# A change to a kernel

A Trainium2 kernel in raw Bass. Each change is traced through the code before it is run; then its result is given, and at the end why.

## The inputs

The reference program's inputs, by name, type and shape:

~~~text
x: float32 [64, 64, 512]
itok_B_0_6: int32 [64]
itok_B_1_198: int32 [64]
cond_1: float32 [64, 1]
itok_B_0_7: int32 [64]
L0_cond_W: float32 [512, 512]
L0_cond_A: float32 [8, 16, 512]
L0_cond_Bm: float32 [8, 512, 16]
L0_cond_scalings: float32 [8]
L1_cond_weights: float32 [200, 64, 64]
L2_cond_Wq: float32 [512, 512]
L2_cond_Wk: float32 [512, 512]
L2_cond_Wv: float32 [512, 512]
L2_cond_Wo: float32 [512, 512]
L3_cond_weights: float32 [8, 64, 64]
~~~

## The kernel

This version passes the check below. Parts that the changes do not touch are left out, as marked.

~~~python
import math
from contextlib import ExitStack
import concourse.bass as bass
from concourse import mybir
F32 = mybir.dt.float32
F32R = mybir.dt.float32r
I32 = mybir.dt.int32
ALU = mybir.AluOpType
ACT = mybir.ActivationFunctionType
AX = mybir.AxisListType
P = 128
SEQS, S, D = 64, 64, 512
NC = D // P
TILES = 2
PT = TILES * P
PAIRS = SEQS * S // PT
PSEQ = PT // S
SEQT = P // S
HEADS, HD = 16, 32
JG = P // HD
HG = 2
ADAPTERS, RANK = 8, 16
MASKED = -1.0e30
BETA_MAX = 4.0
BANK = 512
# ... lines 26 to 40 stand in the diff
        def sem(name):
            return ctx.enter_context(nc.semaphore(name))
# ... lines 43 to 49 stand in the diff
        scal_rows = sb("scal_rows", [P, 1])
        own_rows = sb("own_rows", [PSEQ * RANK, PSEQ])
        own_half = sb("own_half", [PSEQ * RANK, SEQT])
# ... lines 53 to 65 left out
        w_hi = sb("w_hi", [P, NW, NC, D], F32R)
        w_lo = sb("w_lo", [P, NW, NC, D], F32R)
# ... lines 68 to 74 left out
        a_sel = sb("a_sel", [P, NC, PSEQ * RANK])
        b_sel = sb("b_sel", [3 * SEQT * RANK, TILES, D], F32R)
        xa_low = sb("xa_low", [PSEQ * RANK, P])
        xa_sum = sb("xa_sum", [PSEQ * RANK, P])
        xa = sb("xa", [PSEQ * RANK, P])
# ... lines 80 to 88 stand in the diff
        qT = qkT[:, 0]
        kT = qkT[:, 1]
        v = sb("v", [P, TILES, D])
        probs = sb("probs", [P, HG, HEADS * S])
        row_max = sb("row_max", [P, HG, HEADS])
# ... lines 94 to 96 left out
        attnT_hi = sb("attnT_hi", [P, NC, PT], F32R)
        attnT_lo = sb("attnT_lo", [P, NC, PT], F32R)
# ... lines 99 to 103 left out
        w3_in = sb("w3_in", [P, TILES, S])
# ... lines 105 to 121 left out
        bank = [banks[:, b * BANK:(b + 1) * BANK] for b in range(8)]
# ... lines 123 to 144 left out
        w3_loaded = sem("w3_loaded")
# ... lines 146 to 163 left out
        av_mm = sem("av_mm")
# ... lines 165 to 172 left out
        xa_summed = sem("xa_summed")
        xa_scaled = sem("xa_scaled")
        xa_hi_done = sem("xa_hi_done")
        xa_hi_placed = sem("xa_hi_placed")
        xa_lo_placed = sem("xa_lo_placed")
        x0_copied_act = sem("x0_copied_act")
# ... lines 179 to 185 stand in the diff
        k_copied_dve = sem("k_copied_dve")
        q_scaled = sem("q_scaled")
        v_copied = sem("v_copied")
# ... lines 189 to 191 left out
        exp_done = sem("exp_done")
        sum_done = sem("sum_done")
        inv_done = sem("inv_done")
# ... lines 195 to 202 stand in the diff
        y_copied_dve = sem("y_copied_dve")
        w1_ready = sem("w1_ready")
        w3_ready = sem("w3_ready")
        GROUP_A, GROUP_B = 4, 5
        GROUPS_OF = {W0: range(0, 4), WK: range(6, 10), WQ: range(10, 14), WV: range(14, 18), WO: range(18, 22)}
# ... lines 208 to 218 left out
        def key_columns(m, t, r):
            at = (m // 2 * TILES + t) * P + r * S
            return slice(at, at + S)
        def own_tokens(t, r):
            return slice(t * P + r * S, t * P + (r + 1) * S)
# ... lines 224 to 230 stand in the diff
            return ap.rearrange("q (p c) -> q c p", c=NC)
        def in_chunks(ap):
            return ap.rearrange("p (c n) -> p c n", n=P)
        def after(i, n):
            return not isinstance(i, int) or 0 <= i + n < PAIRS
        def out_banks(i):
            return OUT if after(i, 1) else MIX
        def last_attn(ap, t, r):
            return ap.rearrange("p m (t b s) -> p m t b s", t=TILES, b=SEQT)[:, :, t, r]
        def last_attn_bank(t, r):
            return bank[SC[TILES * t + r]][:, 0:PT].rearrange("p (m s) -> p m s", m=NC)
# ... lines 242 to 244 left out
        def in_steps(engine, step):
# ... lines 246 to 248 left out
            for i in range(LAST_ALIKE + 1, PAIRS):
                step(i)
        @block.sync
        def _(sp):
            sp.sem_inc(y_stored, 1)
# ... lines 254 to 261 stand in the diff
            def gather_b(at):
                for n in range(PSEQ):
                    t, b = divmod(n, SEQT)
                    for k, part in enumerate((0, 0, 1)):
                        row = (k * SEQT + b) * RANK
                        sp.dma_start(b_sel[row:row + RANK, t, :].bitcast(F32),
                                     b_parts[part, bass.ds(at[n] * RANK, RANK), :]).then_inc(b_loaded, 16)
            def load_x(i):
                for g in range(JG):
# ... lines 271 to 276 stand in the diff
                sp.dma_start(out_v[i] if isinstance(i, int)
                             else out_v[bass.ds(i, 1)].rearrange("a p t d -> (a p) t d"), y).then_inc(y_stored, 16)
            sp.dma_start(idx0_row[:], idx0.rearrange("(a n) -> a n", a=1)).then_inc(idx0_loaded, 16)
            sp.dma_start(scal_row[:], scal.rearrange("(a n) -> a n", a=1)).then_inc(scal_loaded, 16)
            sp.dma_start(cond_row[:], cond.rearrange("n a -> a n")).then_inc(cond_loaded, 16)
            sp.dma_start(a_nat, A.rearrange("n r d -> (n r) d")).then_inc(a_loaded, 16)
            sp.dma_start(idx1_row[:], idx1.rearrange("(a n) -> a n", a=1)).then_inc(w1_loaded, 16)
            sp.dma_start(idx3_row[:], idx3.rearrange("(a n) -> a n", a=1)).then_inc(w3_loaded, 16)
            sp.wait_ge(w1_loaded, 16)
# ... lines 286 to 296 left out
            def gather_w1(i):
                at = pair_indices(idx1_row, w1.shape[0], i)
                sp.wait_ge(w1_ready, i)
                gather(w1_in, w1, at, w1_loaded, False)
            def turned_in(i):
                sp.wait_ge(x_turned, i - 1)
                load_x(i)
            def gather_own_b(i):
                at = pair_indices(idx0_row, ADAPTERS, i)
                sp.wait_ge(x0_mm, TILES * i)
# ... lines 307 to 326 stand in the diff
                if t == 1:
                    sp.wait_ge(y_copied_dve, PAIRS)
                sp.dma_start(out_v[PAIRS - 1][:, t, :], y[:, t, :]).then_inc(y_stored, 16)
            sp.wait_ge(y_stored, 1 + 16 * (PAIRS + 1))
        @block.tensor
        def _(pe):
# ... lines 333 to 347 left out
            def turn_part(k, dc):
                if dc == 0:
                    if k == W0:
                        pe.wait_ge(diag_added, 1)
                    else:
                        pe.wait_ge(w_loaded[k], 16)
                turn(GROUPS_OF[k][dc], pieces_of(k, dc))
# ... lines 355 to 361 left out
            def spread_rows():
# ... lines 363 to 365 left out
                at = 0
# ... lines 367 to 378 left out
            def first_adapters_up():
                pe.wait_ge(turned_lo, GROUP_B + 1)
                pe.wait_ge(xa_first_split, 1)
                for t in range(TILES):
                    for xa_part, b_part in ((xa_first_hi, b_hi), (xa_first_hi, b_lo), (xa_first_lo, b_hi)):
# ... lines 384 to 395 stand in the diff
                last.then_inc(xa_mm, 1)
            def layer0_part(t, c):
                nc.tensor.matmul(bank[MIX[t]][:], xT_hi[:, c, tok(t)], w_hi[:, W0, c, :],
                                 start=(c == 0), stop=False)
                nc.tensor.matmul(bank[MIX[t]][:], xT_hi[:, c, tok(t)], w_lo[:, W0, c, :],
# ... lines 401 to 403 left out
            def layer0(i):
                pe.wait_ge(xT_split, i)
                for t in range(TILES):
                    for c in range(NC):
                        layer0_part(t, c)
                    adapters_up(i, t)
# ... lines 410 to 421 left out
            def layer1_ready(i):
                pe.wait_ge(w1_ready, i + 1)
                pe.wait_ge(x0_copied_act, i + 1)
                pe.wait_ge(x0_copied_dve, i + 1)
            def layer1():
                mix(x0, w1_own, MIX, x1_mm)
            def turn_x1(i, t, pieces):
                for c in pieces:
                    last = nc.tensor.transpose(bank[X1T[t]][:, c * P:(c + 1) * P],
                                               x1[:, t, c * P:(c + 1) * P], ident[:])
                if pieces[-1] == NC - 1:
                    last.then_inc(x1T_mm, 1)
# ... lines 434 to 445 left out
            def key_part(i, m):
                last = project_T(WK, MIX, m, split=TILES * (i + 1) if m == 0 else None)
                if m % 2 == 1:
                    last.then_inc(k_mm, 1)
            def query_part(m):
                last = project_T(WQ, Q, m)
# ... lines 452 to 462 stand in the diff
                        nc.tensor.matmul(bank[OUT[t]][:], x1T_hi[:, c, tok(t)], w_lo[:, WV, c, :],
                                         start=False, stop=False)
                        last = nc.tensor.matmul(bank[OUT[t]][:], x1T_lo[:, c, tok(t)], w_hi[:, WV, c, :],
                                                start=False, stop=(c == NC - 1))
                    last.then_inc(v_mm, 1)
            def scores(i):
                for mm, k_copied in enumerate((k_copied_act, k_copied_dve)):
                    pe.wait_ge(k_copied, i + 1)
                    pe.wait_ge(q_scaled, 2 * i + mm + 1)
                    for t in range(TILES):
                        for r in range(SEQT):
                            for h in range(2):
                                for j in range(JG):
                                    m, rows = 2 * mm + h, slice(j * HD, (j + 1) * HD)
# ... lines 477 to 480 left out
            def turn_probs(i, g, pieces):
                for at in pieces:
                    n, c = divmod(at, NC)
                    last = nc.tensor.transpose(bank[SC[2 * g + n]][:, c * P:(c + 1) * P],
                                               probs[:, g, at * P:(at + 1) * P], ident[:])
                    if at % NC == NC - 1:
                        last.then_inc(pT_mm, 1)
            def pT_copied(i, groups):
                pe.wait_ge(pT_copied_act, HG * i + groups)
                pe.wait_ge(pT_copied_dve, HG * i + groups)
            def attend():
                for t in range(TILES):
                    for m in range(NC):
                        for r in range(SEQT):
                            for j in range(JG):
                                at = j % 2 * BANK + (m // 2 * TILES + t) * P + m % 2 * S
# ... lines 497 to 501 left out
            def attend_last():
                for t in range(TILES):
                    for m in range(NC):
                        for r in range(SEQT):
                            for j in range(JG):
                                at = j % 2 * BANK + (m // 2 * TILES + t) * P + m % 2 * S
                                head = (JG * m + j) * HD
                                last = nc.tensor.matmul(
                                    last_attn_bank(t, r)[j * HD:(j + 1) * HD, m, :], v[half(r), t, head:head + HD],
                                    probsT[half(r), j // 2, at:at + S], start=True, stop=True)
                    last.then_inc(av_mm, 1)
# ... lines 513 to 521 stand in the diff
                    nc.tensor.matmul(at[:], attnT_hi[:, c, tok(t)], w_lo[:, WO, c, :], start=False, stop=False)
                if not after(i, 1):
                    pe.wait_ge(attn_split, SEQT * (i + t + 1))
                elif t == 0:
                    pe.wait_ge(attn_split, SEQT * (i + 1))
# ... lines 527 to 530 left out
            def layer3_ready(i):
                pe.wait_ge(w3_ready, i + 1)
                pe.wait_ge(x2_added, TILES * (i + 1))
            def layer3(i):
                mix(x2, w3_own, out_banks(i), y_mm)
# ... lines 536 to 597 stand in the diff
            spread_rows()
            for c in range(NC):
# ... lines 600 to 632 left out
            for m in range(NC):
                key_part(0, m)
                if m == 0:
                    pe.wait_ge(tables_done, PSEQ)
                else:
                    turn_part(WV, m)
            pe.wait_ge(turned_lo, GROUPS_OF[WQ][-1] + 1)
            for m in range(NC):
                if m == 2:
# ... lines 642 to 647 stand in the diff
            for t in range(TILES):
                layer2_out(PAIRS - 1, t)
            pe.wait_ge(w3_ready, PAIRS)
            pe.wait_ge(x2_added, TILES * (PAIRS - 1) + 1)
# ... lines 652 to 654 left out
            pe.wait_ge(x2_added, TILES * PAIRS)
            pe.wait_ge(y_copied_act, PAIRS - 1)
# ... lines 657 to 662 left out
        def _(act):
            def copy(dst, src):
                return nc.scalar.activation(dst, src, ACT.Copy)
# ... lines 666 to 671 left out
            def take_hi(g, dst, src=None):
                act.wait_ge(turned, g + 1)
                copy(dst, bank_of_group(g) if src is None else src).then_inc(turned_hi, 1)
            def x_hi(i):
                act.wait_ge(x_turned, i)
                if not (isinstance(i, int) and i == 1):
                    act.wait_ge(x0_mm, TILES * i)
                copy(xT_hi[:], xT[:]).then_inc(xT_hi_done, 1)
            def select_a(i):
                if not (isinstance(i, int) and i == 0):
                    act.wait_ge(xa_mm, i)
                for n in range(PSEQ):
                    at = act.value_load(idx0_row[0:1, bass.ds(i * PSEQ + n, 1)], min_val=0, max_val=ADAPTERS - 1)
                    last = copy(a_sel[:, :, n * RANK:(n + 1) * RANK], a_all[:, :, bass.ds(at * RANK, RANK)])
                last.then_inc(a_ready, 1)
            def xa_low_part(i):
                act.wait_ge(xa_mm, i + 1)
                copy(xa_low[:], bank[DOWN][half(1), 0:P]).then_inc(xa_low_done, 1)
            def xa_hi_part(i):
# ... lines 691 to 696 left out
                for t in range(TILES):
                    for part in (0, 2):
                        last = copy(xa_parts[part * n:(part + 1) * n, t, :], xa_hi[t * n:(t + 1) * n, :])
                last.then_inc(xa_hi_placed, 1)
            def x0_copy(i):
                act.wait_ge(x0_mm, TILES * i + 1)
# ... lines 703 to 709 stand in the diff
                for t in range(TILES):
                    act.wait_ge(x1T_mm, TILES * i + t + 1)
                    copy(x1T_hi[:, :, tok(t)], in_chunks(bank[X1T[t]])).then_inc(x1_hi_done, 1)
            def copy_k(i):
                act.wait_ge(k_mm, 2 * i + 1)
                copy(kT[:, 0:2, :], bank[MIX[0]].rearrange("p (m n) -> p m n", n=PT)).then_inc(k_copied_act, 1)
            def copy_v(i, t):
                act.wait_ge(v_mm, TILES * i + t + 1)
                copy(v[:, t, :], bank[OUT[t]]).then_inc(v_copied, 1)
# ... lines 719 to 721 left out
            def copy_pT(i, g):
                act.wait_ge(pT_mm, 2 * (HG * i + g) + 2)
                copy(probsT[:, g, BANK:2 * BANK], bank[SC[2 * g + 1]]).then_inc(pT_copied_act, 1)
            def copy_y(i):
                act.wait_ge(y_stored, 1 + 16 * i)
                act.wait_ge(y_mm, TILES * SEQT * i + SEQT)
                copy(y[:, 0, :], bank[out_banks(i)[0]]).then_inc(y_copied_act, 1)
            def step(i):
                prev, nxt, nxt2 = after(i, -1), after(i, 1), after(i, 2)
                if nxt2:
                    select_a(i + 2)
# ... lines 733 to 769 stand in the diff
            for t in range(TILES):
                act.wait_ge(xT_mm, t + 1)
                copy(xT_hi[:, :, tok(t)], in_chunks(bank[SC[t]])).then_inc(first_hi_done, 1)
            load_w(WK, Wk)
            for t in range(TILES):
                act.wait_ge(first_lo_done, t + 1)
                copy(xT[:, :, tok(t)], in_chunks(bank[SC[t]])).then_inc(first_copied, 1)
# ... lines 777 to 815 left out
        def _(dve):
            def copy(dst, src):
                return nc.vector.tensor_copy(dst, src)
            def rest(dst, whole, hi):
                return nc.vector.tensor_tensor(dst, whole, hi.bitcast(F32), ALU.subtract)
            def take_lo(g, dst, hi, src=None):
                dve.wait_ge(turned_hi, g + 1)
                rest(dst, bank_of_group(g) if src is None else src, hi).then_inc(turned_lo, 1)
            def turn_x(i):
                dve.wait_ge(x_loaded, 16 * JG * i)
                dve.wait_ge(xa_mm, i)
                nc.vector.transpose(xT[:].rearrange("p c (b j) -> p b c j", j=SQ),
                                    x_in[:].rearrange("p b (e c) -> p b c e", c=NC)).then_inc(x_turned, 1)
            def x_lo(i):
                dve.wait_ge(xT_hi_done, i)
                rest(xT_lo[:], xT[:], xT_hi[:]).then_inc(xT_split, 1)
            def sum_xa(i):
                dve.wait_ge(xa_low_done, i)
                nc.vector.tensor_tensor(xa_sum[:], bank[DOWN][half(0), 0:P], xa_low[:], ALU.add)\
                    .then_inc(xa_summed, 1)
            def scale_xa(i):
                dve.wait_ge(xa_summed, i)
                nc.vector.tensor_tensor(
                    xa[:].rearrange("p (b s) -> p b s", s=S), xa_sum[:].rearrange("p (b s) -> p b s", s=S),
                    own_half[:].unsqueeze(2).to_broadcast([PSEQ * RANK, SEQT, S]), ALU.mult).then_inc(xa_scaled, 1)
            def xa_lo_part(i):
# ... lines 842 to 845 left out
                for t in range(TILES):
                    rows = slice(t * n, (t + 1) * n)
                    last = rest(xa_parts[n:2 * n, t, :], xa[rows, :], xa_hi[rows, :])
                last.then_inc(xa_lo_placed, 1)
            def x0_copy(i):
                dve.wait_ge(x0_mm, TILES * (i + 1))
# ... lines 852 to 858 stand in the diff
                for t in range(TILES):
                    dve.wait_ge(x1_hi_done, TILES * i + t + 1)
                    rest(x1T_lo[:, :, tok(t)], in_chunks(bank[X1T[t]]), x1T_hi[:, :, tok(t)]).then_inc(x1_split, 1)
            def copy_k(i):
                dve.wait_ge(k_mm, 2 * (i + 1))
                copy(kT[:, 2:4, :], bank[MIX[1]].rearrange("p (m n) -> p m n", n=PT)).then_inc(k_copied_dve, 1)
            def scale_q(i):
# ... lines 866 to 881 left out
            def sums(i, g):
                dve.wait_ge(exp_done, HG * i + g + 1)
                nc.vector.tensor_reduce(row_sum[:, g, :], heads(probs[:, g, :]), AX.X, ALU.add).then_inc(sum_done, 1)
                dve.wait_ge(sum_done, HG * i + g + 1)
                nc.vector.reciprocal(row_inv[:, g, :], row_sum[:, g, :]).then_inc(inv_done, 1)
                if g == 1:
                    dve.wait_ge(inv_done, HG * i + g + 1)
                    nc.vector.tensor_tensor(heads(probs[:, g, :]), heads(probs[:, g, :]),
                                            row_inv[:, g, :].unsqueeze(2).to_broadcast([P, HEADS, S]),
                                            ALU.mult).then_inc(probs_done[g], 1)
            def copy_y(i):
                dve.wait_ge(y_stored, 1 + 16 * i)
# ... lines 894 to 900 stand in the diff
                dve.wait_ge(pT_mm, 2 * (HG * i + g) + 1)
                copy(probsT[:, g, 0:BANK], bank[SC[2 * g]]).then_inc(pT_copied_dve, 1)
            def step(i):
                prev, nxt, nxt2 = after(i, -1), after(i, 1), after(i, 2)
                for g in range(HG):
# ... lines 906 to 956 stand in the diff
            dve.wait_ge(idx0_loaded, 16)
            copy(idx0_first[:], idx0_row[:, 0:PSEQ]).then_inc(idx0_cast, 1)
            for t in range(TILES):
                dve.wait_ge(first_hi_done, t + 1)
                rest(xT_lo[:, :, tok(t)], in_chunks(bank[SC[t]]), xT_hi[:, :, tok(t)]).then_inc(first_lo_done, 1)
# ... lines 962 to 1025 left out
        def _(pool):
# ... lines 1027 to 1029 left out
            def build_w1(i):
                if not (isinstance(i, int) and i == 0):
                    pool.wait_ge(x1_mm, TILES * SEQT * i)
                pool.wait_ge(w1_loaded, 16 * (1 + PSEQ) + 16 * PSEQ * i)
                add_identity(w1_own, w1_in).then_inc(w1_ready, 1)
            def build_w3(i):
                if not (isinstance(i, int) and i == 0):
                    pool.wait_ge(y_mm, TILES * SEQT * i)
                pool.wait_ge(w3_loaded, 16 * (1 + PSEQ) + 16 * PSEQ * i)
                add_identity(w3_own, w3_in).then_inc(w3_ready, 1)
# ... lines 1040 to 1064 stand in the diff
            nc.gpsimd.memset(own_rows[:], 1.0).then_inc(consts_step, 1)
            pool.wait_ge(ident_step, 1)
# ... lines 1067 to 1071 left out
            nc.gpsimd.affine_select(out=own_rows[:], in_=own_rows[:], compare_op=ALU.is_ge, fill=0.0, base=0,
                                    pattern=[[-RANK, PSEQ]], channel_multiplier=1).then_inc(consts_step, 1)
# ... lines 1074 to 1118 left out
~~~

## The check

Each version is built for the chip and then run in the instruction-level simulator with its race detector on. The run must end, and the outputs must be finite and agree with the reference within bounds. A version can fail by a data race, a semaphore race, a deadlock, NaN or inf, wrong values, a read of memory that it has not written, or a refusal by the build. The simulator fills memory that was never written with NaN and refuses most reads of bytes that still belong to an earlier tile.

## Change 1, to the kernel above

~~~diff
--- before.py
+++ after.py
@@ -26,15 +26,16 @@
 NW = 5
 W0, WQ, WK, WV, WO = range(NW)
 OUT, MIX, SC = (0, 1), (2, 3), (4, 5, 6, 7)
-X1T, Q = SC[0:2], (OUT[0], MIX[0])
+X1T, Q, AT = SC[0:2], (OUT[0], MIX[0]), (OUT[1], MIX[1])
 SQ = 32
 BLOCKS = PT // SQ
-DOWN = OUT[1]
+DOWN = MIX[1]
 def cond_resid_kernel(nc, x, idx0, idx1, cond, idx3, W, A, Bm, scal, w1, Wq, Wk, Wv, Wo, w3, out):
     x_v = x.rearrange("(i t b) s d -> i (b s) t d", t=TILES, b=SEQT)
     x_blocks = x.rearrange("(i q) (h j) (g n) -> i g j (q h) n", q=PSEQ, j=SQ, g=JG)
     out_v = out.rearrange("(i t b) s d -> i (b s) t d", t=TILES, b=SEQT)
     b_parts = nc.dram_tensor("b_parts", [2, ADAPTERS * RANK, D], F32, kind="Internal").ap()
+    x1_rows = nc.dram_tensor("x1_rows", [PAIRS, TILES, P, D], F32, kind="Internal").ap()
     with ExitStack() as ctx:
         def sb(name, shape, dt=F32):
             return ctx.enter_context(nc.sbuf_tensor(name, shape, dt))
@@ -43,7 +44,6 @@
         ctx.enter_context(nc.allow_non_contiguous_dma(reason="a few small tables are loaded once"))
         ident = sb("ident", [P, P])
         own = sb("own", [P, S])
-        zero = sb("zero", [P, TILES])
         mask = sb("mask", [P, S])
         block_mask = sb("block_mask", [P, P])
         idx0_row = sb("idx0_row", [1, SEQS], I32)
@@ -80,9 +80,8 @@
         xa_hi = sb("xa_hi", [PSEQ * RANK, P], F32R)
         xa_parts = sb("xa_parts", [3 * SEQT * RANK, TILES, P], F32R)
         x0 = sb("x0", [P, TILES, D])
-        x1_both = sb("x1_both", [P, 2, TILES, D])
-        x1 = x1_both[:, 0]
-        x1_kept = x1_both[:, 1]
+        x1 = sb("x1", [P, TILES, D])
+        x1_kept = sb("x1_kept", [P, TILES, D])
         x1T_hi = sb("x1T_hi", [P, NC, PT], F32R)
         x1T_lo = sb("x1T_lo", [P, NC, PT], F32R)
         qkT = sb("qkT", [P, 2, NC, PT])
@@ -179,7 +178,8 @@
         x0_copied_dve = sem("x0_copied_dve")
         x1_copied_act = sem("x1_copied_act")
         x1_copied_dve = sem("x1_copied_dve")
-        x1_kept_done = sem("x1_kept_done")
+        x1_stored = sem("x1_stored")
+        x1_kept_loaded = sem("x1_kept_loaded")
         x1_hi_done = sem("x1_hi_done")
         x1_split = sem("x1_split")
         k_copied_act = sem("k_copied_act")
@@ -195,8 +195,8 @@
         probs_done = [sem(f"probs_done{g}") for g in range(HG)]
         pT_copied_act = sem("pT_copied_act")
         pT_copied_dve = sem("pT_copied_dve")
-        attn_hi_done_act = sem("attn_hi_done_act")
-        attn_hi_done_dve = sem("attn_hi_done_dve")
+        attn_hi_done = sem("attn_hi_done")
+        last_hi_done = sem("last_hi_done")
         attn_split = sem("attn_split")
         x2_added = sem("x2_added")
         y_copied_act = sem("y_copied_act")
@@ -224,7 +224,7 @@
         def attn_of(ap, r):
             return ap.rearrange("p m (t b s) -> p b m t s", t=TILES, b=SEQT)[:, r]
         def attn_bank(r):
-            return bank[OUT[r]].rearrange("p (m t s) -> p m t s", m=NC, t=TILES)
+            return bank[AT[r]].rearrange("p (m t s) -> p m t s", m=NC, t=TILES)
         def every_fourth(ap, c):
             return ap.rearrange("q (p c) -> q c p", c=NC)[:, c, :]
         def in_rows_of_b(ap):
@@ -254,8 +254,8 @@
             def pair_indices(row, rows, i):
                 return [sp.value_load(row[0:1, bass.ds(i * PSEQ + n, 1)], min_val=0, max_val=rows - 1)
                         for n in range(PSEQ)]
-            def gather(dst, table, at, arrived, moved):
-                for n in range(PSEQ):
+            def gather(dst, table, at, arrived, moved, which=range(PSEQ)):
+                for n in which:
                     t, b = divmod(n, SEQT)
                     sp.dma_start(dst[half(b ^ t if moved else b), t, :],
                                  table[bass.ds(at[n], 1), :, :].rearrange("a c e -> (a c) e")).then_inc(arrived, 16)
@@ -271,6 +271,19 @@
                     sp.dma_start(x_in[g * SQ:(g + 1) * SQ], x_blocks[i, g] if isinstance(i, int)
                                  else x_blocks[bass.ds(i, 1), g].rearrange("a j b n -> (a j) b n"))\
                         .then_inc(x_loaded, 16)
+            def one_pair(ap, i):
+                rows = ap[i] if isinstance(i, int) else ap[bass.ds(i, 1)].rearrange("a t p d -> (a t) p d")
+                return rows.rearrange("t p d -> p t d")
+            def store_x1(i):
+                sp.wait_ge(x1_copied_act, i + 1)
+                sp.wait_ge(x1_copied_dve, i + 1)
+                sp.dma_start(one_pair(x1_rows, i), x1[:]).then_inc(x1_stored, 16)
+            def load_x1_rows(i):
+                if after(i, -1):
+                    sp.wait_ge(x2_added, TILES * i)
+                else:
+                    sp.wait_ge(x1_stored, 16)
+                sp.dma_start(x1_kept[:], one_pair(x1_rows, i)).then_inc(x1_kept_loaded, 16)
             def store_y(i):
                 sp.wait_ge(y_copied_act, i + 1)
                 sp.wait_ge(y_copied_dve, i + 1)
@@ -307,20 +320,26 @@
                 gather_b(at)
             gather_w1(1)
             turned_in(2)
+            store_x1(0)
             gather_w1(2)
             def step(i):
                 if after(i, 2):
                     gather_own_b(i + 2)
+                if after(i, 1):
+                    store_x1(i + 1)
+                if after(i, 3):
+                    gather_w1(i + 3)
+                load_x1_rows(i)
+                if after(i, 3):
+                    turned_in(i + 3)
                 if after(i, -1):
                     store_y(i - 1)
-                if after(i, 3):
-                    turned_in(i + 3)
                 if after(i, 1):
                     at3 = pair_indices(idx3_row, w3.shape[0], i + 1)
                     sp.wait_ge(w3_ready, i + 1)
-                    gather(w3_in, w3, at3, w3_loaded, True)
-                if after(i, 3):
-                    gather_w1(i + 3)
+                    gather(w3_in, w3, at3, w3_loaded, True, range(PSEQ - 1))
+                    sp.wait_ge(x1_stored, 16 * (i + 2))
+                    gather(w3_in, w3, at3, w3_loaded, True, range(PSEQ - 1, PSEQ))
             in_steps(sp, step)
             for t in range(TILES):
                 sp.wait_ge(y_copied_act, PAIRS + t)
@@ -384,12 +403,14 @@
                         last = nc.tensor.matmul(bank[MIX[t]][:], xa_part[:, tok(t)], b_part[:],
                                                 start=False, stop=xa_part is xa_first_lo)
                     last.then_inc(x0_mm, 1)
-            def adapters_down(i):
+            def adapters_down(i, x2_of=None):
                 pe.wait_ge(a_ready, i)
                 pe.wait_ge(x_turned, i)
                 n = SEQT * RANK
                 for c in range(NC):
                     for t in range(TILES):
+                        if x2_of is not None and (c, t) == (NC - 1, TILES - 1):
+                            layer3_ready(x2_of)
                         at = (c % 2 * TILES + t) * n
                         last = nc.tensor.matmul(bank[DOWN][at:at + n, 0:P], a_sel[:, c, t * n:(t + 1) * n],
                                                 xT[:, c, tok(t)], start=(c < 2), stop=(c >= 2))
@@ -452,11 +473,9 @@
                 if m % 2 == 1:
                     last.then_inc(q_mm, 1)
             def values(i):
-                if after(i, -1):
-                    pe.wait_ge(attn_split, SEQT * i)
-                for t in range(TILES):
-                    if t == 1 and after(i, 1):
-                        pe.wait_ge(xa_summed, i + 1)
+                for t in range(TILES):
+                    if t == 1 and after(i, -1):
+                        pe.wait_ge(attn_split, SEQT * i)
                     for c in range(NC):
                         nc.tensor.matmul(bank[OUT[t]][:], x1T_hi[:, c, tok(t)], w_hi[:, WV, c, :],
                                          start=(c == 0), stop=False)
@@ -513,9 +532,11 @@
             def layer2_out(i, t):
                 if after(i, 1):
                     pe.wait_ge(v_copied, TILES * (i + 1) + t + 1)
-                if t == 0 or not after(i, 1):
-                    pe.wait_ge(attn_hi_done_act, i + t + 1)
-                    pe.wait_ge(attn_hi_done_dve, i + t + 1)
+                    if t == 0:
+                        pe.wait_ge(attn_hi_done, SEQT * (i + 1))
+                else:
+                    pe.wait_ge(attn_hi_done, SEQT * i + t + 1)
+                    pe.wait_ge(last_hi_done, t + 1)
                 at = bank[out_banks(i)[t]]
                 for c in range(NC):
                     nc.tensor.matmul(at[:], attnT_hi[:, c, tok(t)], w_hi[:, WO, c, :], start=(c == 0), stop=False)
@@ -536,62 +557,71 @@
             def step(i):
                 prev, nxt, nxt2 = after(i, -1), after(i, 1), after(i, 2)
                 values(i)
-                if prev:
-                    for t in range(TILES):
-                        layer2_out(i - 1, t)
-                if nxt:
-                    layer0(i + 1)
-                if prev and nxt:
-                    layer3_ready(i - 1)
+                if not nxt:
+                    last_step(i)
+                    return
+                layer0(i + 1)
                 pe.wait_ge(probs_done[0], i + 1)
                 turn_probs(i, 0, range(7))
-                if nxt:
-                    layer1_ready(i + 1)
+                layer1_ready(i + 1)
                 turn_probs(i, 0, range(7, 8))
-                if nxt:
-                    if prev:
-                        layer3(i - 1)
-                    layer1()
+                layer1()
                 pe.wait_ge(probs_done[1], i + 1)
-                turn_probs(i, 1, range(7))
-                if not nxt:
-                    layer3_ready(i - 1)
-                turn_probs(i, 1, range(7, 8))
-                if not nxt:
-                    layer3(i - 1)
-                    pT_copied(i, HG)
-                    attend_last()
-                    return
+                turn_probs(i, 1, range(8))
                 pT_copied(i, 1)
                 pe.wait_ge(x1_copied_act, i + 2)
                 turn_x1(i + 1, 0, range(NC))
                 pe.wait_ge(x1_copied_dve, i + 2)
-                turn_x1(i + 1, 1, range(NC - 1))
+                turn_x1(i + 1, 1, range(NC))
+                if prev:
+                    for t in range(TILES):
+                        layer2_out(i - 1, t)
+                if nxt2:
+                    adapters_down(i + 2, x2_of=i - 1 if prev else None)
+                elif prev:
+                    layer3_ready(i - 1)
+                if prev:
+                    layer3(i - 1)
+                pe.wait_ge(x1_hi_done, TILES * (i + 2))
+                for m in range(NC):
+                    if m == 2 and nxt2:
+                        pe.wait_ge(xa_summed, i + 2)
+                    key_part(i + 1, m)
+                    if not prev and m > 1:
+                        if m == 2:
+                            pT_copied(0, HG)
+                        turn_part(WO, m - 2)
                 if prev:
                     pe.wait_ge(y_copied_act, i)
-                    pe.wait_ge(y_copied_dve, i)
                 else:
                     pe.wait_ge(v_copied, TILES)
-                pT_copied(i, HG)
-                turn_x1(i + 1, 1, range(NC - 1, NC))
-                attend()
-                pe.wait_ge(x1_hi_done, TILES * (i + 2))
-                for m in range(NC):
-                    key_part(i + 1, m)
-                    if not prev and m > 1:
-                        turn_part(WO, m - 2)
-                pe.wait_ge(attn_split, SEQT * (i + 1))
                 for m in range(NC):
                     if m == 2:
                         pe.wait_ge(k_copied_act, i + 2)
+                    if m == 3:
+                        pe.wait_ge(k_copied_dve, i + 2)
+                        pT_copied(i, HG)
+                        if prev:
+                            pe.wait_ge(y_copied_dve, i)
                     query_part(m)
                     if not prev and m < 2:
                         turn_part(WO, m + 2)
-                if nxt2:
-                    adapters_down(i + 2)
+                attend()
                 if not prev:
                     pe.wait_ge(turned_lo, GROUPS_OF[WO][-1] + 1)
                 scores(i + 1)
+            def last_step(i):
+                for t in range(TILES):
+                    layer2_out(i - 1, t)
+                pe.wait_ge(probs_done[0], i + 1)
+                turn_probs(i, 0, range(8))
+                pe.wait_ge(probs_done[1], i + 1)
+                turn_probs(i, 1, range(7))
+                layer3_ready(i - 1)
+                turn_probs(i, 1, range(7, 8))
+                layer3(i - 1)
+                pT_copied(i, HG)
+                attend_last()
             pe.wait_ge(ident_step, 2)
             turn_first_x()
             pe.wait_ge(consts_step, 13)
@@ -642,6 +672,7 @@
                     pe.wait_ge(k_copied_act, 1)
                 query_part(m)
             pe.wait_ge(turned_lo, GROUPS_OF[WV][-1] + 1)
+            pe.wait_ge(k_copied_dve, 1)
             adapters_down(1)
             scores(0)
             in_steps(pe, step)
@@ -703,7 +734,7 @@
                 copy(x0[:, 0, :], bank[MIX[0]]).then_inc(x0_copied_act, 1)
             def x1_copy(i):
                 if not (isinstance(i, int) and i == 0):
-                    act.wait_ge(x1_kept_done, i)
+                    act.wait_ge(x1_stored, 16 * i)
                 act.wait_ge(x1_mm, TILES * SEQT * i + SEQT)
                 copy(x1[:, 0, :], bank[MIX[0]]).then_inc(x1_copied_act, 1)
             def x1T_hi_part(i):
@@ -733,37 +764,37 @@
                 for g in range(HG):
                     copy_v(i, g)
                     exp(i, g)
-                if nxt:
-                    x0_copy(i + 1)
+                if not nxt:
+                    last_step(i)
+                    return
+                x0_copy(i + 1)
                 copy_pT(i, 0)
-                if not nxt:
-                    copy_pT(i, 1)
+                x1_copy(i + 1)
+                copy_pT(i, 1)
+                x1T_hi_part(i + 1)
+                if nxt2:
+                    x_hi(i + 2)
                 if prev:
                     copy_y(i - 1)
-                if nxt:
-                    x1_copy(i + 1)
-                    copy_pT(i, 1)
-                if nxt:
-                    x1T_hi_part(i + 1)
-                if not nxt:
-                    for t in range(TILES):
-                        act.wait_ge(av_mm, i + t + 1)
-                        copy(last_attn(attnT_hi[:], t, 0), last_attn_bank(t, 0)).then_inc(attn_hi_done_act, 1)
-                    return
+                if nxt2:
+                    xa_low_part(i + 2)
+                    xa_hi_part(i + 2)
+                if not prev:
+                    take_hi(GROUPS_OF[WO][0], w_hi[:, WO, 0, :])
+                copy_k(i + 1)
+                if not prev:
+                    for c in range(1, NC):
+                        take_hi(GROUPS_OF[WO][c], w_hi[:, WO, c, :])
                 act.wait_ge(av_mm, i + 1)
-                copy(attn_of(attnT_hi[:], 0), attn_bank(0)).then_inc(attn_hi_done_act, 1)
-                if nxt2:
-                    x_hi(i + 2)
-                if nxt:
-                    if not prev:
-                        take_hi(GROUPS_OF[WO][0], w_hi[:, WO, 0, :])
-                    copy_k(i + 1)
-                    if not prev:
-                        for c in range(1, NC):
-                            take_hi(GROUPS_OF[WO][c], w_hi[:, WO, c, :])
-                    if nxt2:
-                        xa_low_part(i + 2)
-                        xa_hi_part(i + 2)
+                for r in range(SEQT):
+                    copy(attn_of(attnT_hi[:], r), attn_bank(r)).then_inc(attn_hi_done, 1)
+            def last_step(i):
+                for g in range(HG):
+                    copy_pT(i, g)
+                copy_y(i - 1)
+                for t in range(TILES):
+                    act.wait_ge(av_mm, i + t + 1)
+                    copy(last_attn(attnT_hi[:], t, 0), last_attn_bank(t, 0)).then_inc(attn_hi_done, 1)
             def take_matrix(k):
                 for c, g in enumerate(GROUPS_OF[k]):
                     take_hi(g, w_hi[:, k, c, :])
@@ -852,7 +883,7 @@
                 copy(x0[:, 1, :], bank[MIX[1]]).then_inc(x0_copied_dve, 1)
             def x1_copy(i):
                 if not (isinstance(i, int) and i == 0):
-                    dve.wait_ge(x1_kept_done, i)
+                    dve.wait_ge(x1_stored, 16 * i)
                 dve.wait_ge(x1_mm, TILES * SEQT * (i + 1))
                 copy(x1[:, 1, :], bank[MIX[1]]).then_inc(x1_copied_dve, 1)
             def x1T_lo_part(i):
@@ -894,7 +925,7 @@
                 dve.wait_ge(y_mm, TILES * SEQT * (i + 1))
                 copy(y[:, 1, :], bank[out_banks(i)[1]]).then_inc(y_copied_dve, 1)
             def add_x1(i, t):
-                dve.wait_ge(x1_kept_done, i + 1)
+                dve.wait_ge(x1_kept_loaded, 16 * (i + 1))
                 dve.wait_ge(x2_mm, TILES * i + t + 1)
                 nc.vector.tensor_tensor(x2[:, t, :], bank[out_banks(i)[t]], x1_kept[:, t, :], ALU.add).then_inc(x2_added, 1)
             def copy_pT(i, g):
@@ -906,51 +937,53 @@
                     mask_and_max(i, g)
                 for g in range(HG):
                     sums(i, g)
+                if not nxt:
+                    last_step(i)
+                    return
+                x0_copy(i + 1)
+                copy_pT(i, 0)
+                x1_copy(i + 1)
+                copy_pT(i, 1)
+                x1T_lo_part(i + 1)
+                if nxt2:
+                    turn_x(i + 2)
                 if prev:
                     for t in range(TILES):
                         add_x1(i - 1, t)
-                if nxt:
-                    x0_copy(i + 1)
-                copy_pT(i, 0)
-                if not nxt:
-                    copy_pT(i, 1)
+                if nxt2:
+                    sum_xa(i + 2)
+                    scale_xa(i + 2)
                 if prev:
                     copy_y(i - 1)
-                if nxt:
-                    x1_copy(i + 1)
-                    copy_pT(i, 1)
-                if nxt:
-                    x1T_lo_part(i + 1)
-                if not nxt:
-                    for t in range(TILES):
-                        dve.wait_ge(av_mm, i + t + 1)
-                        copy(last_attn(attnT_hi[:], t, 1), last_attn_bank(t, 1)).then_inc(attn_hi_done_dve, 1)
-                        for r, done in enumerate((attn_hi_done_act, attn_hi_done_dve)):
-                            dve.wait_ge(done, i + t + 1)
-                            rest(last_attn(attnT_lo[:], t, r), last_attn_bank(t, r),
-                                 last_attn(attnT_hi[:], t, r)).then_inc(attn_split, 1)
-                    return
-                dve.wait_ge(av_mm, i + 1)
-                copy(attn_of(attnT_hi[:], 1), attn_bank(1)).then_inc(attn_hi_done_dve, 1)
-                for r, done in enumerate((attn_hi_done_act, attn_hi_done_dve)):
-                    dve.wait_ge(done, i + 1)
+                if nxt2:
+                    xa_lo_part(i + 2)
+                    x_lo(i + 2)
+                if not prev:
+                    for c in range(2):
+                        take_lo(GROUPS_OF[WO][c], w_lo[:, WO, c, :], w_hi[:, WO, c, :])
+                copy_k(i + 1)
+                if not prev:
+                    for c in range(2, NC):
+                        take_lo(GROUPS_OF[WO][c], w_lo[:, WO, c, :], w_hi[:, WO, c, :])
+                scale_q(i + 1)
+                for r in range(SEQT):
+                    dve.wait_ge(attn_hi_done, SEQT * i + r + 1)
                     rest(attn_of(attnT_lo[:], r), attn_bank(r), attn_of(attnT_hi[:], r)).then_inc(attn_split, 1)
-                if nxt2:
-                    turn_x(i + 2)
-                    x_lo(i + 2)
-                if nxt:
-                    if not prev:
-                        for c in range(2):
-                            take_lo(GROUPS_OF[WO][c], w_lo[:, WO, c, :], w_hi[:, WO, c, :])
-                    copy_k(i + 1)
-                    if not prev:
-                        for c in range(2, NC):
-                            take_lo(GROUPS_OF[WO][c], w_lo[:, WO, c, :], w_hi[:, WO, c, :])
-                    scale_q(i + 1)
-                    if nxt2:
-                        sum_xa(i + 2)
-                        scale_xa(i + 2)
-                        xa_lo_part(i + 2)
+            def last_step(i):
+                for t in range(TILES):
+                    add_x1(i - 1, t)
+                for g in range(HG):
+                    copy_pT(i, g)
+                copy_y(i - 1)
+                for t in range(TILES):
+                    dve.wait_ge(av_mm, i + t + 1)
+                    copy(last_attn(attnT_hi[:], t, 1), last_attn_bank(t, 1)).then_inc(last_hi_done, 1)
+                    dve.wait_ge(attn_hi_done, SEQT * i + t + 1)
+                    rest(last_attn(attnT_lo[:], t, 0), last_attn_bank(t, 0), last_attn(attnT_hi[:], t, 0))\
+                        .then_inc(attn_split, 1)
+                    dve.wait_ge(last_hi_done, t + 1)
+                    rest(last_attn(attnT_lo[:], t, 1), last_attn_bank(t, 1), last_attn(attnT_hi[:], t, 1))\
+                        .then_inc(attn_split, 1)
             def take_matrix(k):
                 for c, g in enumerate(GROUPS_OF[k]):
                     take_lo(g, w_lo[:, k, c, :], w_hi[:, k, c, :])
@@ -1040,25 +1073,16 @@
             def with_rows(op, g, rows, done):
                 nc.gpsimd.tensor_tensor(heads(probs[:, g, :]), heads(probs[:, g, :]),
                                         rows[:, g, :].unsqueeze(2).to_broadcast([P, HEADS, S]), op).then_inc(done, 1)
-            def keep_x1(i):
-                if after(i, -1):
-                    pool.wait_ge(x2_added, TILES * i)
-                pool.wait_ge(x1_copied_act, i + 1)
-                pool.wait_ge(x1_copied_dve, i + 1)
-                nc.gpsimd.tensor_tensor(x1_kept, x1, zero[:].unsqueeze(2).to_broadcast([P, TILES, D]), ALU.add)\
-                    .then_inc(x1_kept_done, 1)
             def step(i):
                 for g in range(HG):
                     pool.wait_ge(s_max, HG * i + g + 1)
                     with_rows(ALU.subtract, g, row_max, s_less_max)
                 pool.wait_ge(inv_done, HG * i + 1)
                 with_rows(ALU.mult, 0, row_inv, probs_done[0])
-                keep_x1(i)
-                build_w3(i)
                 if after(i, 2):
                     build_w1(i + 2)
+                build_w3(i)
             nc.gpsimd.memset(ident[:], 0.0).then_inc(ident_step, 1)
-            nc.gpsimd.memset(zero[:], 0.0)
             nc.gpsimd.memset(one_row[:], 1.0)
             nc.gpsimd.memset(from_adapter[:], 1.0).then_inc(consts_step, 1)
             nc.gpsimd.memset(block_mask[:], 0.0).then_inc(consts_step, 1)
~~~

### Trace

1. Hunks in order.
- Constants: adds `AT = (OUT[1], MIX[1])` (banks 1, 3); `DOWN` goes from bank 1 to bank 3; DRAM tensor `x1_rows` is added.
- `zero` is removed; `x1_both` is split into `x1` and `x1_kept`.
- Semaphores: `x1_kept_done` becomes `x1_stored` and `x1_kept_loaded`; the two attention hi semaphores become `attn_hi_done` and `last_hi_done`.
- `attn_bank` uses `AT`.
- SP: `gather(..., which)`, `store_x1`, `load_x1_rows`, a new step order.
- PE: `adapters_down(i, x2_of)`, the `values` waits, the `layer2_out` waits, a reordered `step`, `last_step`, and a prologue wait on `k_copied_dve`.
- ACT and DVE: `x1_copy` waits `x1_stored`; steps reordered; ACT takes both halves of attention hi.
- DVE `add_x1` waits `x1_kept_loaded`.
- Pool: `keep_x1` and the `zero` memset go; `build_w1` now precedes `build_w3`.

2. Space and names. `x1_both` held 2·2·512·4 = 8 KiB per partition; the two new tensors hold 4 KiB each, and `zero` is gone. The printed uses of `zero` were `keep_x1` and a memset without an increment, so no constants count shifts. Both DMAs move fp32 between DRAM and SBUF with partitions in dim 0 and a contiguous last dim; SP may issue them.

3. Does `load_x1_rows(i)` read DRAM before `store_x1(i)` lands? The Trainium skill's DMA page says one queue does not order two DMAs; only the full semaphore does. At i=0 the line is `sp.wait_ge(x1_stored, 16)`. At i=1 the branch waits only `x2_added >= 2`, but step 0 already ran `sp.wait_ge(x1_stored, 16 * (i + 2))` = 32, which covers stores 0 and 1. A middle trip i=7 inherits 128 from step 6, and i=15 inherits 256 from step 14. That wait sits between the two `w3` gathers, ahead of the next step, so the read is ordered.

4. Can two stores share `x1_stored` in flight and satisfy a wait early? Store i+1 waits both `x1_copied` at i+2; those copies wait `x1_stored, 16 * (i+1)`, the full count of stores 0..i. One store is in flight at a time. The same wait protects `x1` from being overwritten under the DMA. PE reads of `x1` by `turn_x1(i)` precede `layer1()` for i+1, whose `x1_mm` the copies await.

5. `x1_kept`: load i overwrites what `add_x1(i-1)` reads, and waits `x2_added, TILES * i`. `add_x1(i)` waits 16(i+1); load i+1 cannot start before it. Loads are serial too.

6. `w3_loaded`: three gathers, then one, still PSEQ=4 per pair, and Pool waits for the total 80+64i. The next batch waits `w3_ready, i + 1`, so no partial mixing arises.

7. Is bank 3 safe as `DOWN`? In step i, `layer1()` fills banks 2 and 3; PE waits `x1_copied_dve, i + 2` before `turn_x1(i + 1, 1, ...)`, hence before `adapters_down(i+2)`. ACT reads half(1), DVE's `sum_xa` follows `xa_low_done`, and PE's next bank 3 write, `key_part` m=2, waits `xa_summed, i + 2`. Its accumulation uses a separate 32-row quadrant per (c%2, t), so `start` bits do not cross groups.

8. The removed `xa_summed` wait in `values` guarded bank 1. Who guards pair 1's sum in bank 3? `adapters_down(1)` comes after `k_copied_dve, 1`. The next writer is `layer0(1)`, t=1, after `adapters_up(1, 0)`, which consumes `xa_parts`, itself made after the sum. Its wait lies in the left-out lines. In the steps `x_lo` now follows `xa_lo_part`, but pair 1 is prepared in a left-out prologue, so this closes only as far as the printed lines go. Whether hidden pair-0 code uses `DOWN` is not shown either.

9. Banks 0 to 3 around attention. `query_part` m=0,1 writes bank 0 after `y_copied_act, i` (or `v_copied` at i=0). m=2,3 writes bank 2 after `k_copied_act, i + 2`. `attend` writes banks 1 and 3 after `y_copied_dve, i`, `k_copied_dve, i + 2` and `pT_copied(i, HG)`, all at m==3. Next, `values(i+1)` t=0 writes bank 0 after `scores` waited both `q_scaled`; t=1 waits `attn_split` 2(i+1), which also frees bank 3 for `layer0`. ACT copies r=1 from bank 3 while DVE subtracts r=0 in bank 1: no shared bank.

10. `v` before `attend`: `layer2_out(i-1)` waits `v_copied` 2i+1 and 2i+2; at i=0 the else branch waits 2.

11. Banks 4 to 7: `turn_x1` follows `pT_copied(i, 1)`, which covers 4 and 5. `scores(i+1)` follows the `x1_split` wait passed as `split=` and the m==3 `pT_copied`. WO transposes in step 0 now run after `pT_copied(0, HG)` at m==2; `bank_of_group` is unseen.

12. Cycles, middle trip i=7. PE: `layer2_out(6)`, `adapters_down(9)` up to its last matmul, `layer3_ready(6)`, `layer3(6)`, then keys 0 and 1, then `xa_summed` 9. DVE: `turn_x(9)` feeds `adapters_down`; `add_x1(6)` feeds `layer3_ready`; then `sum_xa(9)`. ACT: `x_hi(9)`, `copy_y(6)` after `y_mm`, `xa_low_part(9)`. `xa_hi_part` needs `scale_xa`, which DVE reaches before its own `copy_y`. SP: `gather_w1(10)` needs Pool's `build_w1(9)`, which needs layer1 of pair 8, already issued by PE; `load_x1_rows(7)` needs `x2_added` 14; none awaits a later SP item. Pool's move of `build_w1` ahead avoids awaiting `layer3`. No cycle.

13. First trip: `x2_of` is None; key m=2 waits `xa_summed` 2, reached on DVE before any WO work. DVE takes WO chunks 0 and 1 before `copy_k(1)`; ACT's `copy_k(1)` needs keys 0 and 1 only, so it moves on. At i=14 `nxt2` is false: `layer3_ready(13)` is called directly.

14. Last trip. `attn_hi_done` holds 2·15=30, then 31 and 32; waits `SEQT * i + t + 1` match, and `last_hi_done` reaches 1 and 2. `attn_split` 32 and 34 match `SEQT * (i + t + 1)`. `last_step` on DVE runs `add_x1(14)` first; PE's `layer3_ready(14)` awaits 30. `load_x1_rows(15)` follows and feeds the tail.

15. WAR on the attention halves: `layer2_out(i-1)` reads `attnT_hi`/`attnT_lo` in PE's step i before `attend()`, and both writers wait on `av_mm` of that attend, directly or through `attn_hi_done`. `xT`: `turn_x(i+2)` waits `xa_mm, i+2` for PE's reads; `x_lo(i+1)`, earlier on DVE, waited `xT_hi_done` for ACT's read; its own read is covered because `layer0(i+1)` waits `xT_split` and DVE's `x0_copy(i+1)`, before `turn_x(i+2)`, waits that layer's `x0_mm`.

16. No printed fault survives. The riskiest new access is the DRAM read in `load_x1_rows(i)`, closed by `sp.wait_ge(x1_stored, 16 * (i + 2))` in the preceding step. The residual risk is the unseen prologue: the order of `sum_xa(1)` against `copy_k(0)` on DVE, and hidden users of `DOWN`. A pass is expected.

Verdict before the run: it passes the check (chance of passing: 80 in 100).

### Result

The version passed the check. It also gave the right result on a Trainium2 chip.

## Why change 1 passed

A near version deadlocked:

~~~text
DeadlockException: Deadlock detected!
simulate(): machine quiescent with 35 timeline(s) still parked — deadlock:
  core 0 I-1614: parked on SemWait { wait: SyncWait { sync_type: semaphore, id: 154, ant_name: Some("xa_summed"), wait_mode: sem_ge_imm, wait_value: Some(2), wait_reg: None }, receive_overhead_ns: 29 }
  core 0 I-3400: parked on SemWait { wait: SyncWait { sync_type: semaphore, id: 131, ant_name: Some("turned"), wait_mode: sem_ge_imm, wait_value: Some(19), wait_reg: None }, receive_overhead_ns: 8 }
~~~

From that version to this one (the hunks that bear on the fault; 14 others are left out):

~~~diff
--- before.py
+++ after.py
@@ -762,9 +777,9 @@
                 if prev:
                     copy_y(i - 1)
-                else:
-                    take_hi(GROUPS_OF[WO][0], w_hi[:, WO, 0, :])
                 if nxt2:
                     xa_low_part(i + 2)
                     xa_hi_part(i + 2)
+                if not prev:
+                    take_hi(GROUPS_OF[WO][0], w_hi[:, WO, 0, :])
                 copy_k(i + 1)
                 if not prev:
~~~

The easiest break is the first trip, where the WO set-up is interleaved with pair 2's adapters. In PE's `step(0)`, `pe.wait_ge(xa_summed, i + 2)` stands before key m=2, and `turn_part(WO, m - 2)` for the first WO chunk comes after that key. `sum_xa(2)` on DVE waits `xa_low_done` 2, which ACT's `xa_low_part(2)` raises. ACT must therefore issue that copy before it waits for a WO transpose.

The passing code does so: `xa_low_part(i + 2)` and `xa_hi_part(i + 2)` precede `take_hi(GROUPS_OF[WO][0], w_hi[:, WO, 0, :])`. The near version put that `take_hi` in the `else` of `if prev: copy_y(i - 1)`, ahead of them. `GROUPS_OF[WO][0]` is 18, so `take_hi` waits `turned` 19. PE then waits `xa_summed` 2, DVE waits for ACT, and ACT waits for PE. The message prints both parked waits, I-1614 on `xa_summed` 2 and I-3400 on `turned` 19; it prints no engine, so their places on PE and ACT are read from the code.

The deciding rule, that a wait holds everything behind it on the same queue, rests on the code's order and the Trainium skill's PSUM page, which makes the ScalarE and VectorE queues strict FIFO. The DRAM round trip of `x1` is ordered separately: by `sp.wait_ge(x1_stored, 16)` for pair 0 and by the preceding step's `sp.wait_ge(x1_stored, 16 * (i + 2))` for the later pairs.

The trace in hindsight. Step 13 came nearest: it saw that key m=2 waits for `xa_summed` 2 and that DVE reaches the sum before WO work. It never placed ACT's `xa_low_part(2)` before `take_hi`, the order that decides. Its "ACT's copy_k(1) needs keys 0 and 1 only" is false for the queue: ACT first passes `take_hi` of group 18, waiting `turned` 19, which PE raises after key m=2. Step 12's cycle check used i=7, a trip without WO work.

Step 8 (pair 1's prologue), step 11 (`bank_of_group`) and the tail in step 14 rested on left-out lines. The pass shows no simulator fault there, and the separate chip run gave the right result.

To carry over. When a reorder makes one engine wait between pieces of one-time set-up work, walk the first trip on every engine's queue, checking that the work feeding that wait is issued before any wait for the set-up piece behind it.
